# A change to a kernel

A Trainium2 kernel in Tile. Each change is traced through the code before it is run; then its result is given, and at the end why.

## The inputs

From the reference program:

~~~python
kernel_name = 'mk_xattn_seq_d4_seqx_r4_3a6ed1'
~~~

The reference program's inputs, by name, type and shape:

~~~text
x: float32 [4, 1024, 288]
ctx_1152: float32 [4, 64, 288]
mask_BxSxS2_ff0: float32 [4, 1024, 64]
L0_xattn_ln1_g: float32 [288]
L0_xattn_ln1_b: float32 [288]
L0_xattn_wq1: float32 [288, 288]
L0_xattn_bq1: float32 [288]
L0_xattn_wk1: float32 [288, 288]
L0_xattn_bk1: float32 [288]
L0_xattn_wv1: float32 [288, 288]
L0_xattn_bv1: float32 [288]
L0_xattn_wo1: float32 [288, 288]
L0_xattn_bo1: float32 [288]
L0_xattn_ln2_g: float32 [288]
L0_xattn_ln2_b: float32 [288]
L0_xattn_wq2: float32 [288, 288]
L0_xattn_bq2: float32 [288]
L0_xattn_wk2: float32 [288, 288]
L0_xattn_bk2: float32 [288]
L0_xattn_wv2: float32 [288, 288]
L0_xattn_bv2: float32 [288]
L0_xattn_wo2: float32 [288, 288]
L0_xattn_bo2: float32 [288]
L0_xattn_ln3_g: float32 [288]
L0_xattn_ln3_b: float32 [288]
L0_xattn_wfc1: float32 [1152, 288]
L0_xattn_bfc1: float32 [1152]
L0_xattn_wfc2: float32 [288, 1152]
L0_xattn_bfc2: float32 [288]
L1_xattn_Wq: float32 [288, 288]
L1_xattn_Wk: float32 [288, 288]
L1_xattn_Wv: float32 [288, 288]
L1_xattn_Wo: float32 [288, 288]
L1_xattn_Wk_vip: float32 [288, 288]
L1_xattn_Wv_vip: float32 [288, 288]
L1_xattn_Wo_vip: float32 [288, 288]
L2_xattn_ln1_g: float32 [288]
L2_xattn_ln1_b: float32 [288]
L2_xattn_Wq1: float32 [288, 288]
L2_xattn_Wk1: float32 [288, 288]
L2_xattn_Wv1: float32 [288, 288]
L2_xattn_Wo1: float32 [288, 288]
L2_xattn_bo1: float32 [288]
L2_xattn_ln2_g: float32 [288]
L2_xattn_ln2_b: float32 [288]
L2_xattn_Wq2: float32 [288, 288]
L2_xattn_Wk2: float32 [288, 288]
L2_xattn_Wv2: float32 [288, 288]
L2_xattn_Wo2: float32 [288, 288]
L2_xattn_bo2: float32 [288]
L2_xattn_ln3_g: float32 [288]
L2_xattn_ln3_b: float32 [288]
L2_xattn_Wff1: float32 [288, 2304]
L2_xattn_bff1: float32 [2304]
L2_xattn_Wff2: float32 [1152, 288]
L2_xattn_bff2: float32 [288]
L3_xattn_ln1_g: float32 [288]
L3_xattn_ln1_b: float32 [288]
L3_xattn_wq1: float32 [288, 288]
L3_xattn_bq1: float32 [288]
L3_xattn_wk1: float32 [288, 288]
L3_xattn_bk1: float32 [288]
L3_xattn_wv1: float32 [288, 288]
L3_xattn_bv1: float32 [288]
L3_xattn_wo1: float32 [288, 288]
L3_xattn_bo1: float32 [288]
L3_xattn_ln2_g: float32 [288]
L3_xattn_ln2_b: float32 [288]
L3_xattn_wq2: float32 [288, 288]
L3_xattn_bq2: float32 [288]
L3_xattn_wk2: float32 [288, 288]
L3_xattn_bk2: float32 [288]
L3_xattn_wv2: float32 [288, 288]
L3_xattn_bv2: float32 [288]
L3_xattn_wo2: float32 [288, 288]
L3_xattn_bo2: float32 [288]
L3_xattn_ln3_g: float32 [288]
L3_xattn_ln3_b: float32 [288]
L3_xattn_wfc1: float32 [1152, 288]
L3_xattn_bfc1: float32 [1152]
L3_xattn_wfc2: float32 [288, 1152]
L3_xattn_bfc2: float32 [288]
~~~

## The kernel

This version passes the check below. Parts that the changes do not touch are left out, as marked.

~~~python
import math
from contextlib import ExitStack, contextmanager
import concourse.bass as bass
import concourse.tile as tile
from concourse import mybir, bass_isa
from concourse.masks import make_identity
from concourse._compat import with_exitstack
F32 = mybir.dt.float32
BF16 = mybir.dt.bfloat16
I32 = mybir.dt.int32
AF = mybir.ActivationFunctionType
ALU = mybir.AluOpType
AX = mybir.AxisListType
PSUM = bass.MemoryType.PSUM
P = 128
B, S, C, H, D, T, FF = 4, 1024, 288, 16, 18, 64, 1152
NTB = S // P
NT = B * NTB
CK, NC3 = 96, 3
HP = 32
NG = 4
N_VIP = T - 4
MAGIC = 12582912.0
SCALE = 1.0 / math.sqrt(D)
class Net:
# ... lines 26 to 29 left out
        self.wk = None
        self.sm = ctx.enter_context(tc.tile_pool(name="small", bufs=4))
        self.idf = self.cp.tile([P, P], F32, name="idf")
# ... lines 33 to 46 left out
    def work(self, name, bufs=2):
        outer = self.wk
        with self.tc.tile_pool(name=name, bufs=bufs) as self.wk:
            yield
        self.wk = outer
    def ps2(self):
        return self.pa.tile([P, 2, 512], F32, tag="A", name="ps2")
    def ps1(self, dt=F32):
        return self.pb.tile([P, 512 if dt == F32 else 1024], dt, tag="B", name="ps1")
    def tmp(self, n, tag, dt=F32):
        return self.wk.tile([P, n], dt, tag=tag, name=tag)
    def stat(self, shape, tag):
        return self.sm.tile(shape, F32, tag=tag, name=tag)
# ... lines 60 to 69 left out
        st = self.stat([P, NTB, 6], "st")
# ... lines 71 to 78 left out
        nc.scalar.activation(y, y, AF.Exp, scale=-0.5)
# ... lines 80 to 112 left out
        kc = n // width
        am = self.stat([P, 1], "am")
        nc.vector.tensor_reduce(am, h, AX.X, ALU.max, apply_absolute_value=True)
        sc = self.stat([P, 1], "sc")
        nc.vector.tensor_scalar(sc, am, 1.0 / 127.0, 1e-8, ALU.mult, ALU.add)
        rs = self.stat([P, 1], "rs")
# ... lines 119 to 123 left out
        qT = self.wk.tile([width, kc, P], BF16, tag=f"qT{n}", name="qT")
# ... lines 125 to 140 left out
            "T": pool.tile([width, n_in // width, n_out + 1], BF16, name=f"{name}T"),
# ... lines 142 to 150 left out
        oc = n_out // CK
        width, kc, _ = w["T"].shape
# ... lines 153 to 159 left out
        sw = self.sm.tile([CK, oc], F32, tag="wsw", name="wsw")
# ... lines 161 to 169 left out
            t = self.wk.tile([CK, n_in], F32, tag=f"wt{n_in}", name="wt")
# ... lines 171 to 193 left out
                    col = self.wk.tile([CK, P], F32, tag="col", name="col")
# ... lines 195 to 206 left out
    def mm(self, out, lhs, rhs, c0, c1):
        kc = lhs.shape[1]
        for k in range(kc):
            self.nc.tensor.matmul(
                out, lhsT=lhs[:, k, :], rhs=rhs[:, k, c0:c1], start=(k == 0), stop=(k == kc - 1)
            )
# ... lines 213 to 225 left out
        ps = self.ps1()
# ... lines 227 to 230 left out
    def row_tile(self, ap, i):
        return ap[i * HP : (i + 1) * HP]
    def scores_qk(self, qT, kT, g, qt, i):
        ps = self.ps2()
# ... lines 235 to 275 left out
        ps = self.ps1()
        for tt in range(4):
# ... lines 278 to 281 left out
    def pad_tile(self, pool, name, one=False):
        t = pool.tile([P, H, HP], F32, name=name)
        self.nc.gpsimd.memset(t, 0.0)
        if one:
            self.nc.gpsimd.memset(t[:, :, D : D + 1], 1.0)
        return t
    def groups_T(self, dst, pad):
        self.transpose_f32(dst, pad.rearrange("p h d -> p (h d)"), P, NG)
# ... lines 290 to 328 left out
        ps = self.ps2()
# ... lines 330 to 363 left out
    def heads(self, ap):
        return ap.rearrange("p (h d) -> p h d", d=D)
    def per_head(self, ap, n):
        return ap.unsqueeze(2).to_broadcast([P, H, n])
    def quant_block(self, L, w, ctxT, mask, out=None):
# ... lines 369 to 371 left out
    def quant_self(self, L, w):
        tc, nc = self.tc, self.nc
        with tc.tile_pool(name=f"{L}aw", bufs=1) as wp, tc.tile_pool(name=f"{L}at", bufs=1) as at:
# ... lines 375 to 382 left out
            with tc.tile_pool(name=f"{L}ep", bufs=3) as ep, self.work(f"{L}ak"):
                qpad = at.tile([P, NTB, H, HP], F32, name="qpad")
# ... lines 385 to 391 left out
    def quant_ctx(self, L, w, ctxT, mask):
        tc, nc = self.tc, self.nc
        with ExitStack() as es:
            wp = es.enter_context(tc.tile_pool(name=f"{L}cw", bufs=1))
            ct = es.enter_context(tc.tile_pool(name=f"{L}ct", bufs=1))
# ... lines 397 to 408 left out
            with tc.tile_pool(name=f"{L}cn", bufs=2) as np_, self.work(f"{L}cnw"):
# ... lines 410 to 467 left out
    def quant_ff(self, L, w, out):
        tc, nc = self.tc, self.nc
        x = self.x
        with ExitStack() as es:
# ... lines 472 to 476 left out
            with tc.tile_pool(name=f"{L}fn", bufs=1) as np_, self.work(f"{L}fnw"):
# ... lines 478 to 506 left out
        kT = at.tile([P, NG, S], F32, tag="kT", name="kT")
# ... lines 508 to 510 left out
        stats = self.ln_stats(b, 1e-6)
# ... lines 512 to 570 left out
    def vip_block(self, w, ctxT):
        tc, nc = self.tc, self.nc
        x = self.x
        with (
            tc.tile_pool(name="vw", bufs=1) as wp,
            tc.tile_pool(name="vt", bufs=2) as vt,
            self.work("vk"),
        ):
# ... lines 579 to 587 left out
            with tc.tile_pool(name="vn", bufs=1) as np_:
# ... lines 589 to 618 left out
                    qT = vt.tile([P, NG, 512], F32, tag="qT", name="qT")
# ... lines 620 to 710 left out
        nc.scalar.activation(z, z, AF.Exp, scale=-1.0)
# ... lines 712 to 716 left out
        aT = self.wk.tile([CK, NC3, P], F32, tag="aT", name="aT")
        self.transpose_f32(aT, a, CK, NC3)
        ps = self.ps1()
# ... lines 720 to 727 left out
    def fq_self_attn(self, w):
        tc, nc = self.tc, self.nc
        with ExitStack() as es:
# ... lines 731 to 738 left out
            with tc.tile_pool(name="f1w", bufs=1) as wp, tc.tile_pool(name="f1n", bufs=2) as np_:
# ... lines 740 to 747 left out
                        hT = self.wk.tile([CK, NC3, P], F32, tag="aT", name="aT")
# ... lines 749 to 767 left out
            def operands(b, shift, values):
                qT = at.tile([P, NG, S], F32, tag="qT", name="qT")
                kT = at.tile([P, NG, S], F32, tag="kT", name="kT")
                n_in = 3 if values else 2
                for j in range(NTB):
                    y = ld.tile([P, 3 * C], F32, tag="in", name="in")
                    nc.sync.dma_start(y[:, : n_in * C], raw[b][:, j, : n_in * C])
                    for n, (pads, step, dst) in enumerate(
                        ((qpads, qstep, qT), (kpads, q["d"][:, 1:2], kT))
                    ):
                        yn = y[:, n * C : (n + 1) * C]
                        self.fq_levels(yn, q, n)
                        pd = pads[j % 2]
                        nc.vector.tensor_scalar(
                            pd[:, :, :D], self.heads(yn), q["top"][:, n : n + 1], step,
                            ALU.min, ALU.mult,
                        )
                        if n == 0 and shift:
                            nc.gpsimd.tensor_copy(
                                pd[:, :, D : D + 1], nm[:, b * NTB + j, :].unsqueeze(2)
                            )
                        self.groups_T(dst[:, :, j * P : (j + 1) * P], pd)
                    if values:
                        yn = y[:, 2 * C :]
                        nc.vector.tensor_scalar(
                            yn, yn, q["rd"][:, 2:3], MAGIC, ALU.mult, ALU.add
                        )
                        nc.vector.tensor_scalar(
                            yn, yn, MAGIC, q["zp"][:, 2:3], ALU.subtract, ALU.add
                        )
                        nc.vector.tensor_scalar(
                            v[:, j, :, :D], self.heads(yn), 0.0, 255.0, ALU.max, ALU.min
                        )
                return qT, kT
# ... lines 802 to 817 left out
            r = gp.tile([P, NT * H], F32, name="rs")
# ... lines 819 to 848 left out
    def fq_ctx_attn(self, w, ctxT):
        tc, nc = self.tc, self.nc
        with ExitStack() as es:
# ... lines 852 to 854 left out
            wo = self.load_w(gp, w["Wo2"], C, "wo")
# ... lines 856 to 863 left out
            with tc.tile_pool(name="f2n", bufs=1) as np_:
# ... lines 865 to 878 left out
                kpads = [self.pad_tile(np_, f"kpad{n}", one=True) for n in range(2)]
                for b in range(B):
# ... lines 881 to 886 left out
                    kT = self.wk.tile([P, NG, P], F32, tag="qTt", name="qTt")
# ... lines 888 to 897 left out
            with tc.tile_pool(name="f2w", bufs=1) as wp:
# ... lines 899 to 901 left out
                for b in range(B):
                    stats = self.ln_stats(b, 1e-5)
                    for j in range(NTB):
                        t = b * NTB + j
                        h = self.ln_apply(b, j, stats, g2, b2)
                        hT = self.wk.tile([CK, NC3, P], F32, tag="aT", name="aT")
# ... lines 908 to 917 left out
            qpads = [self.pad_tile(gp, f"qpad{n}") for n in range(2)]
# ... lines 919 to 936 left out
            r = gp.tile([P, NT * H], F32, name="rs")
# ... lines 938 to 942 left out
            for t in range(NT):
                b = t // NTB
                qp = qpads[t % 2]
# ... lines 946 to 950 left out
                pb = self.wk.tile([P, H, T], BF16, tag="exb", name="exb")
# ... lines 952 to 964 left out
    def fq_ff(self, w):
# ... lines 966 to 968 left out
        with (
            tc.tile_pool(name="f3w", bufs=1) as wp,
            tc.tile_pool(name="f3t", bufs=2) as ft,
            self.work("f3k"),
        ):
# ... lines 974 to 980 left out
            for b in range(B):
                stats = self.ln_stats(b, 1e-5)
                for hf in range(2):
                    hT = ft.tile([CK, NC3, 512], F32, tag="hT", name="hT")
# ... lines 985 to 1006 left out
                    for j in range(4):
                        t = b * NTB + hf * 4 + j
                        ps = self.ps1()
                        self.mm(ps[:, :C], u[:, :, j * P : (j + 1) * P], w2, 0, C)
                        nc.vector.tensor_tensor(x[:, t, :], x[:, t, :], ps[:, :C], ALU.add)
                        nc.gpsimd.tensor_tensor(x[:, t, :], x[:, t, :], bf2, ALU.add)
class General(Net):
    def __init__(self, net):
        self.tc, self.nc, self.wk = net.tc, net.nc, None
        for k in ("cp", "sm", "idf", "idb", "ones", "x"):
            setattr(self, k, getattr(net, k))
class Fast(Net):
    R_MIN, R_MAX = 1e-30, 1e25
    def __init__(self, ctx, tc):
        super().__init__(ctx, tc)
# ... lines 1022 to 1032 stand in the diff
        nc.vector.tensor_reduce(s, self.bad, AX.X, ALU.max)
        al = self.cp.tile([P, 1], F32, name="bada")
        nc.gpsimd.partition_all_reduce(al, s, P, bass_isa.ReduceOp.max)
        fl = self.cp.tile([1, 1], mybir.dt.int32, name="badi")
        nc.vector.tensor_copy(fl, al[0:1, :])
        return nc.values_load(fl[0:1, 0:1])
    @contextmanager
    def psum8(self, name):
        with self.tc.tile_pool(name=f"{name}p", bufs=8, space=PSUM) as self.pb:
            yield
    def watch_range(self, lo, hi, t, name):
        nc = self.nc
        p = t.shape[0]
        ext = self.sm.tile([p, 2], F32, tag="ext", name=name)
        nc.vector.tensor_reduce(ext[:, 0:1], t, AX.X, ALU.max)
        nc.vector.tensor_reduce(ext[:, 1:2], t, AX.X, ALU.min)
        nc.vector.tensor_scalar(ext[:, 0:1], ext[:, 0:1], hi, None, ALU.is_gt)
        nc.vector.tensor_scalar(ext[:, 1:2], ext[:, 1:2], lo, None, ALU.is_lt)
        n = self.n_bad
        self.n_bad += 1
        nc.vector.tensor_tensor(self.bad[:p, n : n + 1], ext[:, 0:1], ext[:, 1:2], ALU.max)
    def norm_stats(self, b, eps):
        nc = self.nc
        st = self.stat([P, NTB, 6], "st")
        mv = self.stat([P, NTB, 2], "mv")
        for j in range(NTB):
            nc.vector.bn_stats(st[:, j, :], self.x[:, b * NTB + j, :])
            nc.vector.bn_aggr(mv[:, j, :], st[:, j, :])
        ve = self.stat([P, NTB], "ve")
        nc.vector.tensor_scalar(ve, mv[:, :, 1], eps, None, ALU.add)
        y = self.stat([P, NTB], "lny")
        yi = y.bitcast(I32)
        nc.vector.tensor_scalar(yi, ve.bitcast(I32), 1, None, ALU.logical_shift_right)
        nc.vector.tensor_scalar(yi, yi, -1.0, float(0x5F3759DF), ALU.mult, ALU.add)
        for k in range(3):
            t = self.stat([P, NTB], "lnt")
            nc.vector.scalar_tensor_tensor(t, ve, -0.5, y, ALU.mult, ALU.mult)
            nc.vector.tensor_tensor(t, t, y, ALU.mult)
            rstd = self.stat([P, NTB], f"rstd{k}")
            nc.vector.scalar_tensor_tensor(rstd, t, 1.5, y, ALU.add, ALU.mult)
            y = rstd
        nmr = self.stat([P, NTB], "nmr")
        nc.vector.scalar_tensor_tensor(nmr, mv[:, :, 0], -1.0, rstd, ALU.mult, ALU.mult)
        return rstd, nmr
    def norm_apply(self, h, t, stats, g, beta):
        nc = self.nc
        rstd, nmr = stats
        j = t % NTB
        nc.scalar.activation(
            h, self.x[:, t, :], AF.Identity, bias=nmr[:, j : j + 1], scale=rstd[:, j : j + 1]
# ... lines 1083 to 1093 stand in the diff
        nc.vector.reciprocal(rs, sc)
        q = self.wk.tile([P, m, n], BF16, tag=f"q{tag}", name="q")
        for j in range(m):
# ... lines 1097 to 1103 stand in the diff
            now, blocks = blocks[:per], blocks[per:]
            ps = self.ps1(BF16)
            for k, (j, c) in enumerate(now):
                nc.tensor.transpose(
                    ps[:width, k * P : (k + 1) * P], q[:, j, c * width : (c + 1) * width], self.idb
                )
            k = 0
            while k < len(now):
                j, c = now[k]
                r = min(kc - c, len(now) - k)
                if c == 0 and r == kc:
                    nt = (len(now) - k) // kc
                    nc.scalar.copy(
                        qT[:, :, j * P : (j + nt) * P].rearrange("p c (a t) -> p a c t", a=nt),
                        ps[:width, k * P : (k + nt * kc) * P].rearrange(
                            "p (a c t) -> p a c t", a=nt, c=kc
                        ),
                    )
                    k += nt * kc
                else:
                    nc.scalar.copy(
                        qT[:, c : c + r, j * P : (j + 1) * P],
                        ps[:width, k * P : (k + r) * P].rearrange("p (c t) -> p c t", c=r),
                    )
                    k += r
        return qT, sc
    def level_weight(self, pool, np_, parts, n_in, width, name, p=CK, spread=True):
        nc = self.nc
        n_out = sum(wd.shape[0] for wd, _ in parts)
        kc = n_in // width
        w = {"T": pool.tile([width, kc, n_out], BF16, name=f"{name}T")}
        if spread:
            w["sw"] = pool.tile([P, n_out], F32, name=f"{name}sw")
            w["b"] = pool.tile([P, n_out], F32, name=f"{name}b")
        col0 = 0
        for wd, bias in parts:
            no = wd.shape[0]
            oc = no // p
            if spread:
                nc.gpsimd.dma_start(w["b"][:, col0 : col0 + no], bias.partition_broadcast(P))
            wn = np_.tile([p, oc, n_in], F32, tag=f"wn{oc}", name="wn")
            nc.sync.dma_start(wn, wd.rearrange("(c p) i -> p c i", p=p))
            mx = self.sm.tile([p, oc], F32, tag="wmx", name="wmx")
# ... lines 1147 to 1153 stand in the diff
            nc.vector.reciprocal(rsw, sw)
            lo = self.sm.tile([p, oc], F32, tag="wlo", name="wlo")
            nc.vector.tensor_tensor(lo, mn, rsw, ALU.mult)
            nc.vector.tensor_scalar(lo, lo, -1.0, MAGIC, ALU.mult, ALU.add)
            nc.vector.tensor_scalar(lo, lo, MAGIC, -1.0, ALU.subtract, ALU.mult)
            hi = self.sm.tile([p, oc], F32, tag="whi", name="whi")
            nc.vector.tensor_scalar(hi, lo, 255.0, None, ALU.add)
            self.watch_range(-256.0, 1.0, lo, "wext")
            for c in range(oc):
                t = self.wk.tile([p, n_in], F32, tag=f"wt{n_in}", name="wt")
# ... lines 1164 to 1167 left out
                for k0 in range(0, kc, 8):
                    m = min(8, kc - k0)
                    ps = self.ps1(BF16)
                    for k in range(m):
                        nc.tensor.transpose(
                            ps[:width, k * p : (k + 1) * p],
                            q[:, (k0 + k) * width : (k0 + k + 1) * width],
# ... lines 1175 to 1188 left out
                    col = self.wk.tile([p, P], F32, tag="col", name="col")
# ... lines 1190 to 1203 left out
    def level_residual(self, qT, sc, w, t, j):
        nc = self.nc
        ps = self.ps1()
        self.mm(ps[:, :C], qT[:, :, j * P : (j + 1) * P], w["T"], 0, C)
        y = self.tmp(C, "y")
        nc.vector.scalar_tensor_tensor(y, ps[:, :C], sc[:, j : j + 1], w["sw"], ALU.mult, ALU.mult)
        nc.gpsimd.tensor_tensor(self.x[:, t, :], self.x[:, t, :], y, ALU.add)
    def add_bias(self, t, bias):
        xt = self.x[:, t, :]
        self.nc.gpsimd.tensor_tensor(xt, xt, bias, ALU.add)
    def heads_out(self, t0, m, oT, rs, wo):
        nc = self.nc
        a = self.wk.tile([P, m, C], F32, tag="a", name="a")
        for j in range(m):
            ps = self.ps1()
            for g in range(NG):
                nc.tensor.transpose(
                    ps[:, g * P : (g + 1) * P], oT[:, g, j * P : (j + 1) * P], self.idf
                )
            o = ps.rearrange("p (h d) -> p h d", d=HP)
            r = rs[:, t0 + j]
            nc.vector.reciprocal(r, o[:, :, D : D + 1])
            nc.vector.tensor_tensor(
                self.heads(a[:, j, :]), o[:, :, :D], r.to_broadcast([P, H, D]), ALU.mult
            )
            self.add_bias(t0 + j, wo["b"])
# ... lines 1230 to 1304 stand in the diff
            wp = es.enter_context(tc.tile_pool(name=f"{L}cw", bufs=1))
            g2 = self.load_bc(wp, w["ln2_g"], C, "g2")
            b2 = self.load_bc(wp, w["ln2_b"], C, "b2")
            kbd = wp.tile([P, B, NG, 2 * T], F32, name="kbd")
            vbd = wp.tile([P, B, 8, 2, HP], F32, name="vbd")
# ... lines 1310 to 1312 left out
            rs = wp.tile([P, NT, H, 1], F32, name="rs")
            with tc.tile_pool(name=f"{L}cn", bufs=2) as np_, self.work(f"{L}cnw"):
                msk = np_.tile([P, NT, T], F32, name="msk")
# ... lines 1316 to 1320 left out
                self.watch_range(0.0, 0.0, msk.rearrange("p t k -> p (t k)"), "mext")
                wq = self.level_weight(
                    wp, np_, [(w["wq2p"], None)], C, CK, "wq2", p=P, spread=False
                )
                bq2 = np_.tile([P, NG], F32, name="bq2")
                nc.sync.dma_start(bq2, w["bq2p"])
                wo = self.level_weight(wp, np_, [(w["wo2"], w["bo2"])], C, CK, "wo2")
# ... lines 1328 to 1369 left out
            for b in range(B):
                stats = self.norm_stats(b, 1e-5)
                for hf in range(2):
                    t0 = b * NTB + hf * 4
# ... lines 1374 to 1376 left out
                    hT, sc = self.levels_T(h, CK, "i")
                    srep = self.over_tokens(sc)
                    qT = self.wk.tile([P, NG, 512], F32, tag="qTc", name="qTc")
                    oT = self.wk.tile([P, NG, 512], F32, tag="oTc", name="oTc")
# ... lines 1381 to 1391 left out
                    for g in range(NG):
                        e = self.wk.tile([P, 2, 512], F32, tag="ec", name="ec", bufs=4)
                        for pr in range(2):
# ... lines 1395 to 1403 left out
                            nc.scalar.activation(
                                e[:, pr, :], ps, AF.Exp, bias=kb[:, b, g, pr : pr + 1], scale=SCALE
# ... lines 1406 to 1410 left out
                                lhsT=vbd[:, b, 2 * g + pr].rearrange("p r d -> p (r d)"),
                                rhs=e[:, pr, :],
                                start=True,
                                stop=True,
                            )
# ... lines 1416 to 1422 stand in the diff
        for j in range(m):
            col = self.tmp(P, "scol")
            nc.vector.tensor_scalar(col, self.ones, sc[:, j : j + 1], None, ALU.mult)
# ... lines 1426 to 1432 stand in the diff
        nc = self.nc
        for g in range(NG):
            ps = self.ps1()
            n = len(pairs) * NC3
            for k in range(n):
                ctx, w = pairs[k // NC3]
                nc.tensor.matmul(
                    ps[:, : B * T].rearrange("p (b k) -> p b k", b=B),
                    lhsT=w[:, k % NC3, g * P : (g + 1) * P],
                    rhs=ctx[:, k % NC3, :, 0, :],
# ... lines 1443 to 1445 left out
            for i in range(4):
                rows = slice(i * HP, (i + 1) * HP)
                c0 = i % 2 * T
                dst = kbd[rows, :, g, c0 : c0 + T]
                src = ps[rows, : B * T].rearrange("p (b k) -> p b k", b=B)
                if bias is None:
                    nc.vector.tensor_copy(dst, src)
                else:
                    nc.vector.tensor_scalar(dst, src, bias[rows, g : g + 1], None, ALU.add)
    def quant_ff(self, L, w, out):
        tc, nc = self.tc, self.nc
        x = self.x
        with ExitStack() as es:
# ... lines 1459 to 1461 left out
            with tc.tile_pool(name=f"{L}fn", bufs=1) as np_, self.work(f"{L}fnw"):
# ... lines 1463 to 1465 left out
            for b in range(B):
                stats = self.norm_stats(b, 1e-5)
                for j0 in range(0, NTB, 2):
                    t0 = b * NTB + j0
# ... lines 1470 to 1472 left out
                    hT, sc = self.levels_T(h, CK, "i")
                    ff = self.wk.tile([P, 2, FF], F32, tag="ff", name="ff")
                    for j in range(2):
                        self.add_bias(t0 + j, w2["b"])
                        for n in range(3):
                            cols = slice(n * 384, (n + 1) * 384)
                            ps = self.ps1()
                            self.mm(
                                ps[:, :384],
                                hT[:, :, j * P : (j + 1) * P],
# ... lines 1483 to 1486 left out
                            nc.vector.scalar_tensor_tensor(
                                ff[:, j, cols], ps[:, :384], sc[:, j : j + 1], w1["sw"][:, cols],
# ... lines 1489 to 1491 left out
                        nc.scalar.activation(ff[:, j, :], ff[:, j, :], AF.Gelu)
                    fT, fc = self.levels_T(ff, P, "f")
                    for j in range(2):
                        t = t0 + j
# ... lines 1496 to 1553 stand in the diff
        rstep = gp.tile([P, 1], F32, name="rstep")
        nc.vector.reciprocal(rstep, step)
        r = gp.tile([P, NT * H], F32, name="rs")
        nc.vector.reciprocal(r, flat(sums))
        self.watch_range(self.R_MIN, self.R_MAX, r, "wr")
        u = flat(mi)
        nc.scalar.activation(u, u, AF.Exp, scale=step)
# ... lines 1561 to 1565 left out
        parts = gp.tile([P, 3, NT * H], BF16, name="parts")
# ... lines 1567 to 1577 left out
        ps = self.ps1(BF16)
# ... lines 1579 to 1590 left out
        ps = self.ps1()
# ... lines 1592 to 1648 left out
    def vip_block(self, w, ctxT):
        tc, nc = self.tc, self.nc
        x = self.x
        with ExitStack() as es:
# ... lines 1653 to 1660 left out
            with tc.tile_pool(name="vn", bufs=1) as np_, self.work("vk0"):
# ... lines 1662 to 1673 left out
                for n, (kv, ko) in enumerate((("Wvp", "Wop"), ("Wv_vipp", "Wo_vipp"))):
                    wv = self.load_w(np_, w[kv], NG * P, kv)
# ... lines 1676 to 1679 left out
                    wo = np_.tile([P, NG, C], F32, name=ko)
                    nc.sync.dma_start(wo, w[ko].rearrange("(g p) o -> p g o", p=P))
                    wos.append(wo)
                for b in range(B):
                    for g in range(NG):
                        pss = [self.ps1() for _ in range(2)]
# ... lines 1686 to 1698 left out
            for b in range(B):
                for hf in range(2):
                    t0 = b * NTB + hf * 4
# ... lines 1702 to 1705 left out
                    qT = self.wk.tile([P, NG, 512], F32, tag="qT", name="qT")
                    pss = [self.ps1() for _ in range(NG)]
# ... lines 1708 to 1763 left out
    def fq_ctx_attn(self, w, ctxT):
        tc, nc = self.tc, self.nc
        x = self.x
        with ExitStack() as es:
            pool = lambda name, bufs: es.enter_context(tc.tile_pool(name=name, bufs=bufs))
            gp = pool("f2g", 1)
            wo = gp.tile([P, NG, C], F32, name="wo")
# ... lines 1771 to 1780 left out
            with tc.tile_pool(name="f2n", bufs=1) as np_:
# ... lines 1782 to 1784 left out
                kT = np_.tile([P, NG, B, T], F32, name="kT")
# ... lines 1786 to 1835 left out
            with tc.tile_pool(name="f2q", bufs=1) as qp, self.work("f2k0"):
# ... lines 1837 to 1839 left out
                with tc.tile_pool(name="f2m", bufs=1) as np_:
# ... lines 1841 to 1847 left out
                            hT = self.wk.tile([P, 3, 512], F32, tag="hT", name="hT")
# ... lines 1849 to 1866 left out
                step = gp.tile([P, 1], F32, name="step")
# ... lines 1868 to 1940 left out
    def fq_self_attn(self, w):
        tc, nc = self.tc, self.nc
        with ExitStack() as es:
# ... lines 1944 to 1946 left out
            wo = gp.tile([P, NG, C], F32, name="wo")
# ... lines 1948 to 1952 left out
            with tc.tile_pool(name="f1w", bufs=1) as wp, tc.tile_pool(name="f1n", bufs=2) as np_:
# ... lines 1954 to 1956 left out
                for b in range(B):
                    stats = self.ln_stats(b, 1e-5)
                    for j in range(NTB):
                        t = b * NTB + j
                        h = self.ln_apply(b, j, stats, g1, b1)
                        hT = self.wk.tile([CK, NC3, P], F32, tag="aT", name="aT")
# ... lines 1963 to 1973 left out
            step = gp.tile([P, 1], F32, name="step")
# ... lines 1975 to 1977 left out
            qk = gp.tile([P, B, 2, NG, S], BF16, name="qk")
            v = gp.tile([P, NT, C + HP - D], BF16, name="v")
            nc.gpsimd.memset(v[:, :, C:], 0.0)
            with tc.tile_pool(name="f1l", bufs=3) as ld, tc.tile_pool(name="f1a", bufs=1) as at:
# ... lines 1982 to 1985 left out
                for b in range(B):
                    for j in range(NTB):
# ... lines 1988 to 1991 left out
                        for n in range(3):
                            yn = y[:, n * C : (n + 1) * C]
                            self.fq_levels(yn, q, n)
                            dst, src = (
# ... lines 1996 to 2008 left out
            with tc.tile_pool(name="f1e", bufs=3) as ep:
# ... lines 2010 to 2027 left out
            at, ep = pool("f1o", 1), pool("f1p", 3)
# ... lines 2029 to 2031 left out
            for b in range(B):
# ... lines 2033 to 2035 left out
                oT = at.tile([P, NG, S], F32, tag="oT", name="oT")
# ... lines 2037 to 2042 left out
    def attend_levels(self, ep, qT, kT, v, b, oT, step):
        nc = self.nc
        accs = {}
        def values(g, qh, kt, pr, e):
            if (kt, pr) == (0, 0):
                accs[g, qh] = self.ps1()
            acc = accs[g, qh]
            for j in range(2):
                i = 2 * pr + j
                h = 4 * g + i
                nc.tensor.matmul(
                    acc[i * HP : (i + 1) * HP, :],
                    lhsT=v[:, b * NTB + kt, h * D : h * D + HP],
                    rhs=e[:, j, :],
                    start=(kt == 0),
                    stop=(kt == NTB - 1),
                )
            if (kt, pr) == (NTB - 1, 1):
                nc.vector.tensor_copy(oT[:, g, qh * 512 : (qh + 1) * 512], acc)
        late = []
# ... lines 2063 to 2083 left out
        for st in late:
            values(*st)
@with_exitstack
def tile_blocks(ctx: ExitStack, tc: tile.TileContext, a: dict, out: bass.AP):
# ... lines 2088 to 2113 left out
    with tc.If(again > 0):
        gen = General(net)
        load_x()
        with gen.psum("psg"):
            gen.quant_block("gL0", own("L0_"), a["ctxT"], a["mask"])
            gen.vip_block(own("L1_"), a["ctxT"])
            gen.fq_block(own("L2_"), a["ctxT"])
            gen.quant_block("gL3", own("L3_"), a["ctxT"], a["mask"], out)
def _layouts(inputs):
    import numpy as np
    i = {k: np.asarray(v) for k, v in inputs.items()}
    def pad_heads(wT):
        full = np.zeros((wT.shape[0], H, HP), wT.dtype)
        full[:, :, :D] = wT.reshape(-1, H, D)
        return full.reshape(-1, H * HP)
    def rows3(w):
        return np.concatenate([w[:256]] + [w[256:]] * 4)
    a = {
        "x": i["x"].reshape(B * S, C),
        "ctxT": i["ctx_1152"].reshape(B * T, C).T,
        "mask": i["mask_BxSxS2_ff0"],
    }
    for L in ("L0", "L3"):
        w = {k[len(L) + 7 :]: v for k, v in i.items() if k.startswith(f"{L}_xattn_")}
# ... lines 2138 to 2145 stand in the diff
        a[f"L1_{k}"] = pad_heads(w[k].T)
    for k in ("Wv", "Wv_vip", "Wo", "Wo_vip"):
        a[f"L1_{k}"] = w[k].T
    for k in ("Wv", "Wv_vip"):
        a[f"L1_{k}p"] = pad_heads(w[k].T)
    for k in ("Wo", "Wo_vip"):
        a[f"L1_{k}p"] = pad_heads(w[k]).T
    a["L1_Wq3"] = rows3(pad_heads(w["Wq"].T))
    w = {k[len("L2_xattn_") :]: v for k, v in i.items() if k.startswith("L2_xattn_")}
    w["Wqkv1"] = np.concatenate([w.pop("Wq1"), w.pop("Wk1"), w.pop("Wv1")], axis=1)
    w["Wkv2"] = np.concatenate([w["Wk2"], w["Wv2"]], axis=1)
    w["Wk2p"] = pad_heads(w["Wk2"])
    w["Wq23"] = rows3(pad_heads(w["Wq2"]))
    w["Wo2p"] = pad_heads(w["Wo2"].T).T
    w["Wo1p"] = pad_heads(w["Wo1"].T).T
    w["bff1"] = w["bff1"].reshape(2 * FF // P, P).T
    a |= {f"L2_{k}": v for k, v in w.items()}
    return {k: np.ascontiguousarray(v) for k, v in a.items()}
# ... lines 2164 to 2178 left out
~~~

## The check

Each version is built for the chip and then run in the instruction-level simulator with its race detector on. The run must end, and the outputs must be finite and agree with the reference within bounds. A version can fail by a data race, a semaphore race, a deadlock, NaN or inf, wrong values, a read of memory that it has not written, or a refusal by the build. The simulator fills memory that was never written with NaN and refuses most reads of bytes that still belong to an earlier tile. Tile gives a tile its slot at its first write; tiles of one tag take their slots in the order in which the code first writes them, while other ready work may be reordered; a deadlock over slots is found when the kernel is built. The race detector takes semaphore waits and drains, with what follows from them, as order. Queue order serves between TensorE's matmuls and transposes, except in the row-tile case below; on another engine it does not order a compute instruction's write after an earlier compute instruction's read, whatever the distance. It also counts as data races, when nothing orders them, two engines on one PSUM bank and 32-partition quadrant, reads included; two matmuls from different row tiles of one tiling mode into one bank and quadrant; and two Pool instructions in which different Q7 cores both read or both write the same 16 partitions, the cores being counted from each operand's start partition. A wait on an engine's compute instruction covers its earlier compute instructions. Most reads of SBUF or PSUM bytes last written under another tensor's name are refused, padding included.

## Change 1, to the kernel above

~~~diff
--- before.py
+++ after.py
@@ -1022,11 +1022,6 @@
         self.bad = self.cp.tile([P, 32], F32, name="bad")
         self.n_bad = 0
         self.nc.vector.memset(self.bad, 0.0)
-    @contextmanager
-    def psum_attn(self, name):
-        pool = lambda n: self.tc.tile_pool(name=f"{name}{n}", bufs=1, space=PSUM)
-        with pool("s4") as p4, pool("s3") as p3, pool("acc") as pc:
-            yield p4, p3, pc
     def verdict(self):
         nc = self.nc
         s = self.cp.tile([P, 1], F32, name="bads")
@@ -1083,11 +1078,11 @@
         )
         nc.gpsimd.tensor_tensor(h, h, g, ALU.mult)
         nc.gpsimd.tensor_tensor(h, h, beta, ALU.add)
-    def levels_T(self, h, width, tag):
+    def levels_T(self, h, width, tag, qT=None):
         nc = self.nc
         _, m, n = h.shape
         kc = n // width
-        sc = self.stat([P, m], f"sc{tag}")
+        sc = self.sm.tile([P, m], F32, tag=f"sc{tag}", name="sc", bufs=10)
         nc.vector.tensor_reduce(sc, h, AX.X, ALU.max, apply_absolute_value=True)
         nc.vector.tensor_scalar(sc, sc, 1.0 / 127.0, 1e-8, ALU.mult, ALU.add)
         rs = self.stat([P, m], f"rs{tag}")
@@ -1097,7 +1092,8 @@
             t = self.tmp(n, f"qt{tag}")
             nc.vector.tensor_scalar(t, h[:, j, :], rs[:, j : j + 1], MAGIC, ALU.mult, ALU.add)
             nc.vector.tensor_scalar(q[:, j, :], t, MAGIC, None, ALU.subtract)
-        qT = self.wk.tile([width, kc, m * P], BF16, tag=f"qT{tag}", name="qT")
+        if qT is None:
+            qT = self.wk.tile([width, kc, m * P], BF16, tag=f"qT{tag}", name="qT")
         blocks = [(j, c) for j in range(m) for c in range(kc)]
         per = 1024 // P // kc * kc if kc < 8 else 8
         while blocks:
@@ -1147,7 +1143,10 @@
             mn = self.sm.tile([p, oc], F32, tag="wmn", name="wmn")
             nc.vector.tensor_reduce(mx, wn, AX.X, ALU.max)
             nc.vector.tensor_reduce(mn, wn, AX.X, ALU.min)
-            sw = (self.sm if spread else pool).tile([p, oc], F32, tag=f"wsw{oc}", name="wsw")
+            if spread:
+                sw = self.sm.tile([p, oc], F32, tag="wsw", name="wsw")
+            else:
+                sw = pool.tile([p, oc], F32, name=f"{name}sw")
             nc.vector.tensor_tensor(sw, mx, mn, ALU.subtract)
             nc.vector.tensor_scalar(sw, sw, 1.0 / 255.0, 1e-8, ALU.mult, ALU.add)
             rsw = self.sm.tile([p, oc], F32, tag="wrsw", name="wrsw")
@@ -1230,75 +1229,200 @@
         qT, sc = self.levels_T(a, CK, "o")
         for j in range(m):
             self.level_residual(qT, sc, wo, t0 + j, j)
+    @contextmanager
+    def psum_attn(self, name):
+        with (
+            self.tc.tile_pool(name=f"{name}s", bufs=3, space=PSUM) as self.pa,
+            self.tc.tile_pool(name=f"{name}b", bufs=2, space=PSUM) as self.pb,
+        ):
+            yield
     def quant_self(self, L, w):
         tc, nc = self.tc, self.nc
-        with tc.tile_pool(name=f"{L}aw", bufs=1) as wp, tc.tile_pool(name=f"{L}at", bufs=1) as at:
+        with ExitStack() as es:
+            pool = lambda name, bufs: es.enter_context(tc.tile_pool(name=name, bufs=bufs))
+            wp, at = pool(f"{L}aw", 1), pool(f"{L}at", 2)
             with self.psum8(f"{L}w"):
                 g1 = self.load_bc(wp, w["ln1_g"], C, "g1")
                 b1 = self.load_bc(wp, w["ln1_b"], C, "b1")
                 with tc.tile_pool(name=f"{L}an", bufs=2) as np_, self.work(f"{L}anw"):
-                    wqkv = self.level_weight(
-                        wp, np_, [(w[f"w{k}1"], w[f"b{k}1"]) for k in "qkv"], C, CK, "wqkv"
+                    wqk = []
+                    for k in "qk":
+                        m = self.level_weight(
+                            wp, np_, [(w[f"w{k}1p"], None)], C, CK, f"w{k}1", p=P, spread=False
+                        )
+                        m["b"] = wp.tile([P, NG], F32, name=f"b{k}1")
+                        nc.sync.dma_start(m["b"], w[f"b{k}1p"])
+                        wqk.append(m)
+                    wv = self.level_weight(wp, np_, [(w["wv1"], w["bv1"])], C, CK, "wv1")
+                    wo = self.level_weight(wp, np_, [(w["wo1"], w["bo1"])], C, CK, "wo1")
+            ep = pool(f"{L}ep", 6)
+            es.enter_context(self.work(f"{L}ak"))
+            rs = wp.tile([P, NT, H, 1], F32, name="rs")
+            es.enter_context(self.psum_attn(f"{L}x"))
+            def levels(b):
+                hT = at.tile([CK, NC3, S], BF16, tag="hT", name="hT")
+                srep = at.tile([P, S], F32, tag="srep", name="srep")
+                scs = []
+                state[b] = {"hT": hT, "srep": srep, "sc": scs}
+                stats = self.norm_stats(b, 1e-6)
+                yield
+                for j in range(0, NTB, 2):
+                    h = self.wk.tile([P, 2, C], F32, tag="h", name="h")
+                    for n in range(2):
+                        self.norm_apply(h[:, n, :], b * NTB + j + n, stats, g1, b1)
+                    cols = slice(j * P, (j + 2) * P)
+                    _, sc = self.levels_T(h, CK, "i", hT[:, :, cols])
+                    scs.append(sc)
+                    yield
+                    self.over_tokens(sc, srep[:, cols])
+                    yield
+            def values(b):
+                st = state[b]
+                v = at.tile([P, NTB, H * (D + 1) + HP - D - 1], F32, tag="v", name="v")
+                st["v"] = v
+                nc.gpsimd.memset(v[:, :, H * (D + 1) :], 0.0)
+                vh = v[:, :, : H * (D + 1)].rearrange("p j (h d) -> p j h d", d=D + 1)
+                nc.gpsimd.memset(vh[:, :, :, D : D + 1], 1.0)
+                for j in range(NTB):
+                    ps = self.ps1()
+                    self.mm(ps[:, :C], st["hT"][:, :, j * P : (j + 1) * P], wv["T"], 0, C)
+                    y = self.tmp(C, "y")
+                    sc = st["sc"][j // 2][:, j % 2 : j % 2 + 1]
+                    nc.vector.scalar_tensor_tensor(
+                        y, ps[:, :C], sc, wv["sw"], ALU.mult, ALU.mult
                     )
-                    wo = self.level_weight(wp, np_, [(w["wo1"], w["bo1"])], C, CK, "wo")
-            with tc.tile_pool(name=f"{L}ep", bufs=4) as ep, self.work(f"{L}ak"):
-                qpads = [self.pad_tile(at, f"qpad{n}") for n in range(2)]
-                kpads = [self.pad_tile(at, f"kpad{n}") for n in range(2)]
-                v = at.tile([P, NTB, H, HP], F32, name="v")
-                nc.gpsimd.memset(v, 0.0)
-                nc.gpsimd.memset(v[:, :, :, D : D + 1], 1.0)
-                rs = at.tile([P, NT, H, 1], F32, name="rs")
-                for b in range(B):
-                    qT = at.tile([P, NG, S], F32, tag="qT", name="qT")
-                    kT = at.tile([P, NG, S], F32, tag="kT", name="kT")
-                    oT = at.tile([P, NG, S], F32, tag="oT", name="oT")
-                    with self.psum8(f"{L}p{b}"):
-                        self.self_operands(b, g1, b1, wqkv, qpads, kpads, qT, kT, v)
-                    with self.psum_attn(f"{L}x{b}") as pools:
-                        self.attend(ep, pools, qT, kT, v, oT)
-                    with self.psum8(f"{L}o{b}"):
-                        for j in range(0, NTB, 2):
-                            self.heads_out(
-                                b * NTB + j, 2, oT[:, :, j * P : (j + 2) * P], rs, wo
-                            )
-                self.watch_range(
-                    self.R_MIN, self.R_MAX, rs.rearrange("p t h o -> p (t h o)"), "wt"
-                )
-    def self_operands(self, b, g1, b1, wqkv, qpads, kpads, qT, kT, v):
-        nc = self.nc
-        stats = self.norm_stats(b, 1e-6)
-        for j in range(NTB):
-            if j % 2 == 0:
-                h = self.wk.tile([P, 2, C], F32, tag="h", name="h")
-                for n in range(2):
-                    self.norm_apply(h[:, n, :], b * NTB + j + n, stats, g1, b1)
-                hT, sc = self.levels_T(h, CK, "i")
-            y = self.tmp(3 * C, "yqkv")
-            for n in range(2):
+                    nc.gpsimd.tensor_tensor(
+                        vh[:, j, :, :D], self.heads(y), self.heads(wv["b"]), ALU.add
+                    )
+                    yield
+            def operands(b, g):
+                st = state[b]
+                qk = []
+                for k, m in zip("qk", wqk):
+                    d = at.tile([P, S], F32, tag=f"{k}T", name=f"{k}T")
+                    qk.append(d)
+                    for hf in range(2):
+                        cols = slice(hf * 512, (hf + 1) * 512)
+                        ps = self.ps1()
+                        for c in range(NC3):
+                            nc.tensor.matmul(
+                                ps,
+                                lhsT=m["T"][:, c, g * P : (g + 1) * P],
+                                rhs=st["hT"][:, c, cols],
+                                start=(c == 0),
+                                stop=(c == NC3 - 1),
+                            )
+                        nc.vector.scalar_tensor_tensor(
+                            d[:, cols], ps, m["sw"][:, g : g + 1], st["srep"][:, cols],
+                            ALU.mult, ALU.mult,
+                        )
+                        nc.vector.tensor_scalar(
+                            d[:, cols], d[:, cols], m["b"][:, g : g + 1], None, ALU.add
+                        )
+                        yield
+                st["qk", g] = qk
+            def output(b):
+                a = state[b]["a"]
+                for j in range(0, NTB, 2):
+                    for n in range(2):
+                        self.add_bias(b * NTB + j + n, wo["b"])
+                    aT, sc = self.levels_T(a[:, j : j + 2, :], CK, "o")
+                    yield
+                    for n in range(2):
+                        self.level_residual(aT, sc, wo, b * NTB + j + n, n)
+                        yield
+                del state[b]
+            def heads_done(b, g, qh, acc):
+                o = self.tmp(512, "oT")
+                nc.vector.tensor_copy(o, acc)
                 ps = self.ps1()
-                self.mm(
-                    ps[:, :432],
-                    hT[:, :, j % 2 * P : (j % 2 + 1) * P],
-                    wqkv["T"],
-                    n * 432,
-                    (n + 1) * 432,
-                )
-                nc.vector.scalar_tensor_tensor(
-                    y[:, n * 432 : (n + 1) * 432],
-                    ps[:, :432],
-                    sc[:, j % 2 : j % 2 + 1],
-                    wqkv["sw"][:, n * 432 : (n + 1) * 432],
+                for tt in range(4):
+                    nc.tensor.transpose(
+                        ps[:, tt * P : (tt + 1) * P], o[:, tt * P : (tt + 1) * P], self.idf
+                    )
+                o = ps.rearrange("p (t i d) -> p t i d", t=4, i=4)
+                t0 = b * NTB + qh * 4
+                r = rs[:, t0 : t0 + 4, 4 * g : 4 * g + 4, :]
+                nc.vector.reciprocal(r, o[:, :, :, D : D + 1])
+                nc.vector.tensor_tensor(
+                    state[b]["a"][:, qh * 4 : qh * 4 + 4, g * 72 : (g + 1) * 72].rearrange(
+                        "p t (i d) -> p t i d", d=D
+                    ),
+                    o[:, :, :, :D],
+                    r.to_broadcast([P, 4, 4, D]),
                     ALU.mult,
-                    ALU.mult,
-                )
-            qp, kp = qpads[j % 2], kpads[j % 2]
-            for n, dst in enumerate((qp[:, :, :D], kp[:, :, :D], v[:, j, :, :D])):
-                cols = slice(n * C, (n + 1) * C)
-                nc.gpsimd.tensor_tensor(
-                    dst, self.heads(y[:, cols]), self.heads(wqkv["b"][:, cols]), ALU.add
-                )
-            self.groups_T(qT[:, :, j * P : (j + 1) * P], qp)
-            self.groups_T(kT[:, :, j * P : (j + 1) * P], kp)
+                )
+            state = {}
+            side = []
+            def step(n=1):
+                while side and n:
+                    if next(side[0], side) is side:
+                        side.pop(0)
+                    else:
+                        n -= 1
+            def run(gen):
+                for _ in gen:
+                    pass
+            late = []
+            def weigh(b, g, qh, kt, es_):
+                st = state[b]
+                if kt == 0:
+                    st["acc"] = self.ps1()
+                acc = st["acc"]
+                for i in range(4):
+                    h = 4 * g + i
+                    nc.tensor.matmul(
+                        acc[i * HP : (i + 1) * HP, :],
+                        lhsT=st["v"][:, kt, h * (D + 1) : h * (D + 1) + HP],
+                        rhs=es_[i // 2][:, i % 2, :],
+                        start=(kt == 0),
+                        stop=(kt == NTB - 1),
+                    )
+                if kt == NTB - 1:
+                    heads_done(b, g, qh, acc)
+                    if (g, qh) == (NG - 1, 1):
+                        side.append(output(b))
+            run(levels(0))
+            run(operands(0, 0))
+            run(values(0))
+            for b in range(B):
+                state[b]["a"] = at.tile([P, NTB, C], F32, tag="a", name="a")
+                for g in range(NG):
+                    if g + 1 < NG:
+                        side.insert(0, operands(b, g + 1))
+                    elif b + 1 < B:
+                        while side:
+                            step()
+                        side.append(operands(b + 1, 0))
+                    if g == 1 and b + 1 < B:
+                        side.append(levels(b + 1))
+                        side.append(values(b + 1))
+                    qT, kT = state[b]["qk", g]
+                    for qh in range(2):
+                        for kt in range(NTB):
+                            pss = [self.ps2() for _ in range(2)]
+                            for i in range(4):
+                                nc.tensor.matmul(
+                                    pss[i // 2][:, i % 2, :],
+                                    lhsT=self.row_tile(kT, i)[:, kt * P : (kt + 1) * P],
+                                    rhs=self.row_tile(qT, i)[:, qh * 512 : (qh + 1) * 512],
+                                    start=True,
+                                    stop=True,
+                                )
+                            es_ = []
+                            for ps in pss:
+                                e = ep.tile([P, 2, 512], F32, tag="e", name="e")
+                                nc.scalar.activation(e, ps, AF.Exp, scale=SCALE)
+                                es_.append(e)
+                            late.append((b, g, qh, kt, es_))
+                            if len(late) > 1:
+                                weigh(*late.pop(0))
+                            step()
+            while late:
+                weigh(*late.pop(0))
+            while side:
+                step()
+            self.watch_range(self.R_MIN, self.R_MAX, rs.rearrange("p t h o -> p (t h o)"), "wt")
     def quant_ctx(self, L, w, ctxT, mask):
         tc, nc = self.tc, self.nc
         with ExitStack() as es:
@@ -1416,7 +1540,7 @@
                         nc.scalar.copy(oT[:, g, :], ps)
                     self.heads_out(t0, 4, oT, rs, wo)
             self.watch_range(self.R_MIN, self.R_MAX, rs.rearrange("p t h o -> p (t h o)"), "wt")
-    def over_tokens(self, sc):
+    def over_tokens(self, sc, srep=None):
         nc = self.nc
         m = sc.shape[1]
         ps = self.ps1()
@@ -1426,7 +1550,8 @@
             nc.tensor.matmul(
                 ps[:, j * P : (j + 1) * P], lhsT=col, rhs=self.idf, start=True, stop=True
             )
-        srep = self.wk.tile([P, m * P], F32, tag="srep", name="srep")
+        if srep is None:
+            srep = self.wk.tile([P, m * P], F32, tag="srep", name="srep")
         nc.scalar.copy(srep, ps[:, : m * P])
         return srep
     def pair_keys(self, kbd, pairs, bias=None):
@@ -1496,58 +1621,6 @@
                         self.level_residual(fT, fc, w2, t, j)
                         if out is not None:
                             nc.sync.dma_start(out[t * P : (t + 1) * P, :], x[:, t, :])
-    def attend(self, ep, pools, qT, kT, v, oT):
-        nc = self.nc
-        p4, p3, pc = pools
-        items = [
-            (g, qh, kt, i)
-            for g in range(NG)
-            for qh in range(2)
-            for kt in range(NTB)
-            for i in range(4)
-        ]
-        sets = []
-        while items:
-            n = 4 - len(sets) % 2
-            sets.append(items[:n])
-            items = items[n:]
-        accs = {}
-        def values(st, e):
-            for j, (g, qh, kt, i) in enumerate(st):
-                if (kt, i) == (0, 0):
-                    accs[g, qh] = pc.tile([P, 512], F32, tag="acc", name="acc")
-                acc = accs[g, qh]
-                nc.tensor.matmul(
-                    acc[i * HP : (i + 1) * HP, :],
-                    lhsT=v[:, kt, 4 * g + i, :],
-                    rhs=e[:, j, :],
-                    start=(kt == 0),
-                    stop=(kt == NTB - 1),
-                )
-                if (kt, i) == (NTB - 1, 3):
-                    nc.vector.tensor_copy(oT[:, g, qh * 512 : (qh + 1) * 512], acc)
-        late = []
-        for s, st in enumerate(sets):
-            n = len(st)
-            if s % 2 == 0:
-                ps = p4.tile([P, 4, 512], F32, tag="s4", name="s4")
-            else:
-                ps = p3.tile([P, 3, 512], F32, tag="s3", name="s3")
-            for j, (g, qh, kt, i) in enumerate(st):
-                nc.tensor.matmul(
-                    ps[:, j, :],
-                    lhsT=self.row_tile(kT, i)[:, g, kt * P : (kt + 1) * P],
-                    rhs=self.row_tile(qT, i)[:, g, qh * 512 : (qh + 1) * 512],
-                    start=True,
-                    stop=True,
-                )
-            e = ep.tile([P, 4, 512], F32, tag="e", name="e")
-            nc.scalar.activation(e[:, :n, :], ps[:, :n, :], AF.Exp, scale=SCALE)
-            late.append((st, e))
-            if len(late) > 2:
-                values(*late.pop(0))
-        for st in late:
-            values(*st)
     def prob_shift(self, gp, mi, sums, step):
         nc = self.nc
         flat = lambda ap: ap.rearrange("p t h -> p (t h)")
@@ -2138,8 +2211,9 @@
         w["wk2"] = pad_heads(w["wk2"].T)
         w["bk2"] = pad_heads(w["bk2"][None, :]).reshape(NG, P).T
         w["wv2"] = w["wv2"].T
-        w["wq2p"] = pad_heads(w["wq2"].T).T
-        w["bq2p"] = pad_heads(w["bq2"][None, :]).reshape(NG, P).T
+        for k in ("q2", "q1", "k1"):
+            w[f"w{k}p"] = pad_heads(w[f"w{k}"].T).T
+            w[f"b{k}p"] = pad_heads(w[f"b{k}"][None, :]).reshape(NG, P).T
         a |= {f"{L}_{k}": v for k, v in w.items()}
     w = {k[len("L1_xattn_") :]: v for k, v in i.items() if k.startswith("L1_xattn_")}
     for k in ("Wq", "Wk", "Wk_vip"):
~~~

### Trace

1. Hunks in order.
- The old `psum_attn` (4+3+1 banks) goes.
- `levels_T` takes an optional `qT`; its `sc` gets `bufs=10`.
- `level_weight` splits `sw`: tag `wsw` in `sm`, or its own name in `pool`.
- The new `psum_attn` sets `self.pa` (3 bufs) and `self.pb` (2 bufs).
- `quant_self` is rewritten around generators `levels`, `values`, `operands`, `output`, with `weigh` and `heads_done`.
- `over_tokens` takes an optional `srep`.
- `attend` and `self_operands` go.
- `_layouts` adds `wq1p`, `wk1p`, `bq1p`, `bk1p`.

2. PSUM count. `ps2` is [P,2,512] F32, two banks, times 3 is 6; `ps1` is one bank, times 2 is 2. The total is 8. The weight phase's `psum8` closes before `psum_attn` is entered, so the two never coexist.

3. Does `acc` starve the `B` tag? `st["acc"] = self.ps1()` at kt=0 stays live through kt=7. Every side piece (`operands` half, `values` j, `over_tokens`, the `levels_T` chunk, `level_residual`) takes one `ps1` and evacuates it before its `yield`. At kt=7, `heads_done` emits `tensor_copy(o, acc)` before asking for its own `ps`. In code order at most two are live, and a released slot comes from a free pool, so the second slot can serve all side work. The `A` tag: two tiles per kt, each with its exp emitted in the same trip, against three slots. No cycle appears.

4. SBUF slots. `late` holds one item after each trip and two just before `weigh`, so four `e` tiles against six. `qT`/`kT` (2): g is read while g+1 is written, and g-1 has had its last score matmul emitted. `v` (2): v(b-1) is last read by the late item weighed in the first trip of b; v(b+1) starts no earlier than g=1. `hT` and `srep` behave alike. `a` (2): a(2) is first written in b=2, after output(0) was drained in b=1. `sci`: four per batch, at most eight live, against ten.

5. Does `state[b]["qk", g]` exist when read? `operands` has 4 yields and sets the key on the fifth `next`. It is inserted at index 0 and each g makes 2*8=16 `step` calls, so the key exists. At g=3 with b<3 the side list is drained, then `operands(b + 1, 0)` is appended with `levels(b + 1)` and `values(b + 1)` complete; 16 steps finish it. For b=3, g=3 nothing new is needed. `operands(b,3)` interrupts `values(b+1)`, but `y` is consumed before that yield, and `v` and `sc` stay live in slots nobody else claims meanwhile.

6. `del state[b]`: is it early? `output(b)` is appended only from the last `weigh` of b (g=3, qh=1, kt=7), which occurs in the first trip of b+1 or in the final `while late`. No later `weigh` uses b. `output` makes 12 yields and is finished by g=1 of the next batch or, for the last batch, at the end.

7. Row and column tiles. Score matmul i has K=32 at partitions 32i, writing `pss[i // 2][:, i % 2, :]`: four row tiles, four banks. When a slot passes from rows 0,1 to rows 2,3, the exp that read both banks stands between as a semaphore-ordered access. The `acc` matmuls have K=128 and M=32 at output partitions 32i, so one bank but four quadrants; `start` at kt=0 clears per bank and quadrant, as the Trainium skill's PSUM page measures, so the four groups do not erase each other.

8. V layout. Width 16*19+13=317. Head 0 reads 0:32; head 7 reads 133:165; head 15 reads 285:317, ending exactly at the bound. Columns 304:317 are memset, each column 19h+18 is 1.0, and `vh[:, j, :, :D]` fills the rest for all 8 j. Rows 19..31 of a head's quadrant hold the next head's products or zeros, finite and unused: `heads_done` reads `:D` and D only.

9. Q/K layout. `pad_heads(w["wq1"].T).T` is [512, 288], giving oc=4, and output row g*128+p matches `m["sw"][:, g : g + 1]` through `(c p)`. Padding rows give sw=1e-8, levels 0, bias 0. `bq1p` is [P, 4]. `srep[p, t]` is sc of token t, from col transposed times identity. The result (product * sw * srep) + bias is the old value in transposed form. The tail that returns `sw` for `spread=False` is left out; the context block's wq takes that same branch.

10. Do q and k scale tiles collide? `wp` has one buffer, and names `wq1sw` and `wk1sw` are distinct, as are `wq1T`, `wk1T`, `bq1`, `bk1`. The old oc tag would have been shared; the change separates them.

11. `levels_T` into `hT[:, :, cols]`: kc=3, per=6, six blocks for m=2, so one copy with nt=2 writing [96, 2, 3, 128]. Four calls fill 1024 columns. `srep` is filled by four 256-column copies. Both are complete before the first `operands`, by `run(levels(0))` or the drain.

12. `heads_done` operands. Transposes fill 4*128 columns; the view (t i d) is token tile, head, dim. `r` is [P,4,4,1], broadcast to [P,4,4,18]; destination columns g*72+i*18+d equal head 4g+i. Only one input is PSUM. Each pattern has at most three free dims, which fits the 3-D tensor_tensor layout if partitions are counted apart; the skill's 4-D operand description counts elements along the partition. Vector writes only SBUF, and Pool reads no PSUM.

13. Space per partition. x 36,864; `at` 2*(6144+4096+10144+4096+4096+9216)=75,584; `ep` 24,576; weights, norms and `rs` about 18,700; work tags about 24,300; constants and small near 8,000. That is near 188,000 of about 212,992, with the unseen constants the only gap.

14. Residual order. `add_bias` and `level_residual` touch x rows of b only after `levels(b)` read them; `levels(b + 1)` reads other rows. `watch_range` is called as often as before (four weight parts plus `rs`), so `bad` does not overflow its 32 columns.

15. Weighing. No fault follows from the printed lines. The riskiest new access is the long-lived `acc` sharing the two-slot `B` tag with side work; `nc.vector.tensor_copy(o, acc)` ahead of the next `ps1`, plus single-tile side pieces, closes it. The forecast is a pass, with residual doubt over slot handling and hidden lines.

Verdict before the run: it passes the check (chance of passing: 83 in 100).

### Result

The version passed the check. It also gave the right result on a Trainium2 chip.

## Why change 1 passed

A near version deadlocked:

~~~text
DeadlockException: Deadlock detected!
Tile v_2799 (needed by I-2800, InstMemset from kernel.py::1280) is waiting for a slot of tag 'v' (without tag= or offset=, a tile's tag is its name) of pool 'L0at' (bufs=2); all of that tag's slots are held by v_1329, v_588.
Tile wsw_169 (needed by I-170, InstTensorTensor from kernel.py::1147) is waiting for a slot of tag 'wsw4' of pool 'L0aw' (bufs=1); all of that tag's slots are held by wsw_103.
Tile col_292 (needed by I-293, InstTensorScalarPtr from kernel.py::1186) is waiting for a slot of tag 'col' (without tag= or offset=, a tile's tag is its name) of pool 'L0anw' (bufs=2); all of that tag's slots are held by col_286, col_289.
[cut]
~~~

From that version to this one:

~~~diff
--- before.py
+++ after.py
@@ -1144,5 +1144,8 @@
             nc.vector.tensor_reduce(mx, wn, AX.X, ALU.max)
             nc.vector.tensor_reduce(mn, wn, AX.X, ALU.min)
-            sw = (self.sm if spread else pool).tile([p, oc], F32, tag=f"wsw{oc}", name="wsw")
+            if spread:
+                sw = self.sm.tile([p, oc], F32, tag="wsw", name="wsw")
+            else:
+                sw = pool.tile([p, oc], F32, name=f"{name}sw")
             nc.vector.tensor_tensor(sw, mx, mn, ALU.subtract)
             nc.vector.tensor_scalar(sw, sw, 1.0 / 255.0, 1e-8, ALU.mult, ALU.add)
~~~

`quant_self` now calls `level_weight(..., p=P, spread=False)` twice in `for k in "qk"`, both into the one-buffer pool `wp`. Each padded weight has 512 rows, so `oc` is 4. Both scale tiles stay needed, because `operands` reads `m["sw"][:, g : g + 1]` for every group and batch. Two long-lived tiles must therefore not share a one-slot tag. The new `sw = pool.tile([p, oc], F32, name=f"{name}sw")` makes them `wq1sw` and `wk1sw`, each with its own slot.

The near version used `tag=f"wsw{oc}"`. Its message names the pair: `wsw_169` waits for tag `wsw4` of pool `L0aw` (bufs=1), held by `wsw_103`. The holder is not released until the q operands of the last batch are computed. Those come after the write of `wsw_169` in code order, and the scores also need k, which needs `wsw_169`. The `v` and `col` waits are likely consequences; the message does not show their links. The rule comes from the message together with the code.

The old tag was harmless in the earlier kernel. There `quant_self` built its weights with spreading, so `sw` went to `sm`, and `quant_ctx` made only one `spread=False` weight in its `wp`.

The trace in hindsight. The forecast was right. Step 10 decided it: `wq1sw` and `wk1sw` are distinct and "The old oc tag would have been shared". It did not follow that sharing to a deadlock, which the near version's message supplies. Recounted: 8 PSUM banks, 16 `step` calls per group against 4 yields in `operands`, 12 yields in `output`, `v` width 317, `at` 75,584 bytes. Step 9 left the tail that returns `sw` open, and step 13 left the unseen constants open; the clean build and correct output settle both. Step 3 found no cycle over tag `B`; the doubt over slot handling that step 15 kept is settled by the build for this code order. The chip run gave the right result, so the new tile layout and PSUM use worked there as well.

To carry over. When a helper that allocates from a `bufs=1` pool gains a second call into the same pool, check that every tile still needed when the second call writes its tiles has its own slot, for instance through its own tag or, without `tag=`, its own name; a tag built from a shape, such as `wsw{oc}`, collides as soon as two calls share the shape.
